# Parallel routed rotary attention and per-unit MLP block with residual

A Trainium2 kernel in raw Bass, and a series of changes to it. Each change is traced through the code, then its result is given.

The kernel runs 32 batches of 256 tokens, with a prologue and a `steps` body of 16 head steps per batch that is unrolled for the first and last batch and looped by pairs between. Each engine has its own queue: sync issues the loads, stores and the `place` copies, tensor does projections, scores and mixing, scalar evacuates PSUM and evaluates exponentials and sines, vector does routing, masking and softmax scaling, and gpsimd adds rotated halves and slot sums. The work of batch b + 1 (norm, routing, position tables, gate) is spread over the head steps of batch b, and the output of batch b - 1 is finished at k == 3. Many buffers have two halves chosen by batch, head or head-pair parity. Counting semaphores, with thresholds computed from the batch and head number, order the reuse of SBUF and PSUM.

## The inputs

The reference program's inputs, by name, type and shape:

~~~text
L0_attn_x: float32 [32, 256, 128]
L0_attn_wq: float32 [128, 1024]
L0_attn_wk: float32 [128, 256]
L0_attn_wv: float32 [128, 256]
L0_attn_wr: float32 [128, 64]
L0_attn_wo: float32 [1024, 128]
L0_ffn_Win: float32 [128, 64]
L0_ffn_bin_: float32 [64]
L0_ffn_W1: float32 [64, 16]
L0_ffn_b1: float32 [64, 16]
L0_ffn_W2: float32 [64, 16]
L0_ffn_b2: float32 [64]
L0_ffn_Wout: float32 [64, 128]
L0_ffn_bout: float32 [128]
~~~

## The kernel

This version passes the check below.

~~~python
import concourse.bass as bass
from concourse import mybir
from contextlib import ExitStack
import numpy as np
B, N, E = 32, 256, 128
NH, NKV, D, ND = 16, 4, 64, 4
HP = NH // 2
NB = N // 128
F = D // 2
M, INNER = 64, 16
SCALE = float(D) ** -0.5
BIG = 1.0e9
EPS = 1.0e-5
ROUND = 12582912.0
TURN = 6.283185
C_ID, C_TRI, C_BEFORE, C_FREQ, C_COLS = 0, 128, 256, 384, 385
def shape_constants():
    c = np.zeros((128, C_COLS), np.float32)
    row, col = np.arange(128)[:, None], np.arange(128)[None, :]
    c[:, C_ID:C_ID + 128] = row == col
    c[:, C_TRI:C_TRI + 128] = np.where(col > row, -BIG, 0.0)
    c[:, C_BEFORE:C_BEFORE + 128] = row < col
    freq = 1.0 / 10000.0 ** (np.arange(0, D, 2, dtype=np.float64) / D)
    c[:, C_FREQ] = (freq / (2 * np.pi)).astype(np.float32)[np.arange(128) % F]
    return c
def routed_attention_block(nc, x, wq, wk, wv, wr, wo, Win, bin_, W1, b1, W2, b2, Wout, bout, consts, out):
    fp32, bf16 = mybir.dt.float32, mybir.dt.bfloat16
    ALU, ACT, AX = mybir.AluOpType, mybir.ActivationFunctionType, mybir.AxisListType
    ctx = ExitStack()
    with ctx:
        def sb(name, shape, dt=fp32):
            return ctx.enter_context(nc.sbuf_tensor(name, shape, dt))
        def sem(name):
            return ctx.enter_context(nc.semaphore(name))
        cst = sb("cst", [128, C_COLS])
        ident = cst[:, C_ID:C_ID + 128]
        ident_bf = sb("ident_bf", [128, 128], bf16)
        before_bf = sb("before_bf", [128, 128], bf16)
        ones_bf = sb("ones_bf", [128, 128], bf16)
        causal0 = sb("causal0", [128, 2, 128])
        causal1 = sb("causal1", [128, 2, 256])
        quarter = sb("quarter", [128, 1])
        eps = sb("eps", [128, 1])
        wq_sb = sb("wq_sb", [128, NH * D])
        wq_rot = sb("wq_rot", [128, NH * D])
        wk_two = sb("wk_two", [128, NKV, 2, D])
        wk_rot = sb("wk_rot", [128, NKV, 2, D])
        wv_sb = sb("wv_sb", [128, NKV * D])
        wr_sb = sb("wr_sb", [128, NH * ND])
        wo_sb = sb("wo_sb", [128, HP, E])
        win_sb = sb("win_sb", [128, M])
        wout_sb = sb("wout_sb", [128, NB, E])
        bin_sb = sb("bin_sb", [128, 1])
        b2_sb = sb("b2_sb", [128, 1])
        w1_sb = sb("w1_sb", [128, INNER])
        b1_sb = sb("b1_sb", [128, INNER])
        w2_sb = sb("w2_sb", [128, INNER])
        bout_sb = sb("bout_sb", [128, E])
        mean = sb("mean", [128, B * NB])
        rstd = sb("rstd", [128, B * NB])
        va, vb, vc = (sb(n, [128, B * NB]) for n in ("va", "vb", "vc"))
        x_ln = sb("x_ln", [128, 2, NB, E])
        x_res = sb("x_res", [128, 2, NB, E])
        xn = sb("xn", [128, NB, E])
        xnT = sb("xnT", [128, 2, N])
        lg = sb("lg", [128, NB * NH, ND])
        ge0 = sb("ge0", [128, NB * NH, 3])
        ge1 = sb("ge1", [128, NB * NH, 2])
        ge2 = sb("ge2", [128, NB * NH, 1])
        win = sb("win", [128, NB * NH, ND])
        mem = sb("mem", [128, NB * NH, ND])
        mem_bf = sb("mem_bf", [128, NB * NH, ND], bf16)
        low = sb("low", [128, NB * NH, 1])
        slot = sb("slot", [128, 2, NB * NH, ND])
        sel = sb("sel", [128, NB * NH, 2, ND])
        sv = sb("sv", [128, NB * NH, 2])
        se = sb("se", [128, NB * NH, 2])
        smax = sb("smax", [128, NB * NH, 1])
        ssum = sb("ssum", [128, NB * NH, 1])
        wslot = sb("wslot", [128, 2, NB, NH, 2])
        pos_bf = sb("pos_bf", [128, NB * NH, 2], bf16)
        code = sb("code", [64, 2, 2, 2 * N])
        turns = sb("turns", [128, 2, 2 * N])
        whole = sb("whole", [128, 2, 2 * N])
        cs = sb("cs", [128, 2, HP, 2, 2 * N])
        prod = sb("prod", [128, 2, 2, 2 * N])
        rot = sb("rot", [128, 2, 2, 2 * N])
        qk = sb("qk", [128, 2, 2, 2, 2 * N])
        neg_s = sb("neg_s", [128, 2, 3, 512])
        neg_max = sb("neg_max", [128, 2, 4])
        expd = sb("expd", [128, 2, 3, 512])
        total = sb("total", [128, 2, 4])
        recip = sb("recip", [128, 2, 4])
        coef = sb("coef", [128, 2, 4])
        sums = sb("sums", [128, 2, 768])
        probs = sb("probs", [128, 2, 384])
        probsT = sb("probsT", [128, 2, 384])
        v_sb = sb("v_sb", [128, 2, NB, NKV * D])
        yT = sb("yT", [128, HP, N])
        sT = sb("sT", [128, 128])
        hT = sb("hT", [128, 4, 128])
        gT = sb("gT", [128, 2, 128])
        part = sb("part", [128, NB, E])
        res = sb("res", [128, 2, NB, E])
        wk_in = prod[:, 0, 0, 0:NKV * D]
        st = expd[:, 0, 0, 0:B * NB * 6].rearrange("p (t c) -> p t c", c=6)
        def pb(name):
            return ctx.enter_context(nc.psum_tensor(name, [128, 512], fp32))
        p_score = [pb(f"p_score{u}") for u in range(3)]
        p_q, p_k, p_misc, p_pt, p_y = (pb(n) for n in ("p_q", "p_k", "p_misc", "p_pt", "p_y"))
        consts_in, weights_in = sem("consts_in"), sem("weights_in")
        x_all_in, norm_step, std_ready = sem("x_all_in"), sem("norm_step"), sem("std_ready")
        norm_sync, weights_made, consts_made = sem("norm_sync"), sem("weights_made"), sem("consts_made")
        zeroed, stats_read = sem("zeroed"), sem("stats_read")
        x_ln_in = [sem("x_ln_in0"), sem("x_ln_in1")]
        x_res_in = [sem("x_res_in0"), sem("x_res_in1")]
        stored = [sem("stored0"), sem("stored1")]
        xn_made, xnT_mm, xnT_made = sem("xn_made"), sem("xnT_mm"), sem("xnT_made")
        logits_mm, logits_made, sT_made = sem("logits_mm"), sem("logits_made"), sem("sT_made")
        route_step, mem_made, slot_made, slot_exp = sem("route_step"), sem("mem_made"), sem("slot_made"), sem("slot_exp")
        diff_made, wslot_made = sem("diff_made"), sem("wslot_made")
        pos_mm, pos_sel, pos_made = sem("pos_mm"), sem("pos_sel"), sem("pos_made")
        code_mm, code_made = sem("code_mm"), sem("code_made")
        v_mm, v_made = sem("v_mm"), sem("v_made")
        turn_mm, turn_made, whole_made = sem("turn_mm"), sem("turn_made"), sem("whole_made")
        frac_made, abs_made, table_made = sem("frac_made"), sem("abs_made"), sem("table_made")
        q_mm, k_mm, q_prod, k_prod = sem("q_mm"), sem("k_mm"), sem("q_prod"), sem("k_prod")
        rot_made = sem("rot_made")
        qk_in = [sem("qk_in0"), sem("qk_in1")]
        score_mm, score_neg, exp_made, slots_added = sem("score_mm"), sem("score_neg"), sem("exp_made"), sem("slots_added")
        coef_step, probs_made, pt_mm, pt_made = sem("coef_step"), sem("probs_made"), sem("pt_mm"), sem("pt_made")
        y_mm, yT_made = sem("y_mm"), sem("yT_made")
        relu_made, g_step = sem("relu_made"), sem("g_step")
        pe_waited, dve_waited = sem("pe_waited"), sem("dve_waited")
        out_mm, out_read, out_made = sem("out_mm"), sem("out_read"), sem("out_made")
        WEIGHT_LOADS = 7 + 6 * NB
        x_tok = x.rearrange("b (n p) e -> p b n e", p=128)
        out_tok = out.rearrange("b (n p) e -> p b n e", p=128)
        def wait(eng, s, value):
            if not (isinstance(value, int) and value <= 0):
                eng.wait_ge(s, value)
        def first(b):
            return isinstance(b, int) and b == 0
        def loads_of(b, par):
            return b * 8 + (16 - 8 * par)
        def body(eng, steps, prologue):
            prologue()
            steps(0, 0, True)
            with eng.Fori(0, (B - 2) // 2) as i:
                steps(i * 2 + 1, 1, True)
                steps(i * 2 + 2, 0, True)
            steps(B - 1, 1, False)
        def lagged(b, k, lag):
            g = k - lag
            if g < 0:
                return b - 1, g + NH, not first(b)
            return b, g, g < NH
        block = ctx.enter_context(nc.Block())
        @block.sync
        def _(sp):
            def load_ln(nb, par):
                wait(sp, xn_made, nb - 1)
                sp.dma_start(x_ln[:, par], x_tok[:, bass.ds(nb, 1)]).then_inc(x_ln_in[par], 16)
            def place(b, hp, par):
                H, r = b * HP + hp, hp % 2
                wait(sp, rot_made, 2 * H + 2)
                wait(sp, score_mm, 6 * H - 6)
                if hp == 0:
                    sp.wait_ge(code_made, 2 * b + 2)
                for h in range(2):
                    sp.dma_start(qk[64 * h:64 * h + 64, r, :, h, :], rot[64 * h:64 * h + 64, r]).then_inc(qk_in[r], 16)
                    head = 2 * hp + h
                    c0 = 64 - 64 * h
                    sp.dma_start(qk[c0:c0 + ND, r, :, h, :], code[ND * head:ND * head + ND, par]).then_inc(qk_in[r], 16)
            def prologue():
                sp.dma_start(cst[:, :], consts).then_inc(consts_in, 16)
                stage = cs[:, 1].rearrange("p a b c -> p (a b c)").rearrange("p (t n e) -> p t n e", t=B, n=NB)
                for q in range(4):
                    sp.dma_start(stage[:, 8 * q:8 * q + 8], x_tok[:, 8 * q:8 * q + 8]).then_inc(x_all_in, 16)
                sp.dma_start(wq_sb[:, :], wq).then_inc(weights_in, 16)
                sp.dma_start(wk_in, wk).then_inc(weights_in, 16)
                sp.dma_start(wv_sb[:, :], wv).then_inc(weights_in, 16)
                sp.dma_start(wr_sb[:, :], wr).then_inc(weights_in, 16)
                sp.dma_start(wo_sb[:, :, :], wo.rearrange("(h p) e -> p h e", p=128)).then_inc(weights_in, 16)
                sp.dma_start(win_sb[:, :], Win).then_inc(weights_in, 16)
                sp.dma_start(bout_sb[:, :], bout.rearrange("(o e) -> o e", o=1).broadcast_to([128, E])).then_inc(weights_in, 16)
                col = lambda v: v.rearrange("(m o) -> m o", o=1)
                for blk in range(NB):
                    rows = slice(64 * blk, 64 * blk + 64)
                    for dst, src in ((w1_sb, W1), (b1_sb, b1), (w2_sb, W2)):
                        sp.dma_start(dst[rows, :], src).then_inc(weights_in, 16)
                    sp.dma_start(bin_sb[rows, :], col(bin_)).then_inc(weights_in, 16)
                    sp.dma_start(b2_sb[rows, :], col(b2)).then_inc(weights_in, 16)
                load_ln(0, 0)
                sp.wait_ge(zeroed, 2)
                for blk in range(NB):
                    sp.dma_start(wout_sb[64 * blk:64 * blk + 64, blk, :], Wout).then_inc(weights_in, 16)
                place(0, 0, 0)
            def steps(b, par, more):
                for k in range(NH):
                    if k == 0 and more:
                        load_ln(b + 1, 1 - par)
                    if k == 2:
                        wait(sp, out_made, b - 1)
                        sp.dma_start(x_res[:, par], x_tok[:, bass.ds(b, 1)]).then_inc(x_res_in[par], 16)
                    if k == 6:
                        if not first(b):
                            sp.wait_ge(out_made, b)
                            sp.dma_start(out_tok[:, bass.ds(b - 1, 1)], res[:, 1 - par]).then_inc(stored[1 - par], 16)
                    if k % 2 == 0 and k < NH - 2:
                        place(b, k // 2 + 1, par)
                    if k == NH - 2 and more:
                        place(b + 1, 0, 1 - par)
            body(sp, steps, prologue)
            sp.wait_ge(out_made, B)
            sp.dma_start(out_tok[:, B - 1:B], res[:, (B - 1) % 2]).then_inc(stored[(B - 1) % 2], 16)
            sp.wait_ge(stored[0], 16 * (B // 2))
            sp.wait_ge(stored[1], 16 * (B // 2))
        @block.tensor
        def _(pe):
            mm = nc.tensor.matmul
            def transpose_x(nb, par):
                pe.wait_ge(xn_made, nb + 1)
                wait(pe, turn_made, HP * nb)
                for blk in range(NB):
                    last = nc.tensor.transpose(p_misc[:, 128 * blk:128 * blk + 128], xn[:, blk, :], ident)
                last.then_inc(xnT_mm, 1)
            def logits(nb, par):
                pe.wait_ge(xnT_made, nb + 1)
                for blk in range(NB):
                    mm(p_misc[:, 64 * blk:64 * blk + 64], xnT[:, par, 128 * blk:128 * blk + 128], wr_sb[:, :],
                       start=True, stop=True)
                for blk in range(NB):
                    last = mm(p_misc[64 * blk:64 * blk + 64, 128:256], win_sb[:, :],
                              xnT[:, par, 128 * blk:128 * blk + 128], start=True, stop=True)
                last.then_inc(logits_mm, 1)
            def values(nb, par):
                pe.wait_ge(logits_made, nb + 1)
                pe.wait_ge(sT_made, nb + 1)
                wait(pe, out_read, nb - 1)
                for blk in range(NB):
                    last = mm(p_misc[:, 256 * blk:256 * blk + 256], xnT[:, par, 128 * blk:128 * blk + 128],
                              wv_sb[:, :], start=True, stop=True)
                last.then_inc(v_mm, 1)
            def positions(nb, par):
                pe.wait_ge(mem_made, nb + 1)
                pe.wait_ge(v_made, nb + 1)
                m = mem_bf[:, :, :].rearrange("p (n h) d -> p n (h d)", n=NB)
                mm(p_misc[:, 0:64], before_bf[:, :], m[:, 0], start=True, stop=True)
                mm(p_misc[:, 64:128], ones_bf[:, :], m[:, 0], start=True, stop=False)
                mm(p_misc[:, 64:128], before_bf[:, :], m[:, 1], start=False, stop=True).then_inc(pos_mm, 1)
            def codes(nb, par):
                pe.wait_ge(slot_made, nb + 1)
                pe.wait_ge(pos_sel, nb + 1)
                pe.sem_inc(pe_waited, 1)
                for s in range(2):
                    for blk in range(NB):
                        at = 256 * s + 128 * blk
                        last = nc.tensor.transpose(p_misc[0:64, at:at + 128], slot[:, s, NH * blk:NH * blk + NH, :].rearrange("p h d -> p (h d)"), ident)
                last.then_inc(code_mm, 1)
            def turn(nb, hp):
                if hp == 0:
                    pe.wait_ge(pos_made, nb + 1)
                    pe.wait_ge(code_made, 2 * nb + 2)
                wait(pe, turn_made, HP * nb + hp)
                for s in range(2):
                    for blk in range(NB):
                        at = 256 * s + 128 * blk
                        for h in range(2):
                            one = pos_bf[:, NH * blk + 2 * hp + h, s:s + 1].broadcast_to([128, D])
                            last = mm(p_misc[64 * h:64 * h + 64, at:at + 128], one, ident_bf[:, :], start=True, stop=True)
                last.then_inc(turn_mm, 1)
            def project(b, hp, par):
                H = b * HP + hp
                pe.wait_ge(xnT_made, b + 1)
                wait(pe, q_prod, H)
                mm(p_q[:, 0:256], wq_sb[:, 128 * hp:128 * hp + 128], xnT[:, par], start=True, stop=True)
                mm(p_q[:, 256:512], wq_rot[:, 128 * hp:128 * hp + 128], xnT[:, par], start=True, stop=True).then_inc(q_mm, 1)
                if hp % 2 == 0:
                    wait(pe, k_prod, H)
                    kv = hp // 2
                    mm(p_k[:, 0:256], wk_two[:, kv].rearrange("p a d -> p (a d)"), xnT[:, par], start=True, stop=True)
                    mm(p_k[:, 256:512], wk_rot[:, kv].rearrange("p a d -> p (a d)"), xnT[:, par],
                       start=True, stop=True).then_inc(k_mm, 1)
            def scores(b, g):
                G, h, r = b * NH + g, g % 2, (g // 2) % 2
                H_in_ring = b * (HP // 2) + g // 4
                if h == 0:
                    pe.wait_ge(qk_in[r], 64 * H_in_ring + 64)
                q, key = qk[:, r, 0, h, :], qk[:, r, 1, h, :].rearrange("p (t j) -> p t j", t=2)
                wait(pe, score_neg, 3 * G - 2)
                for s in range(2):
                    last = mm(p_score[0][:, 256 * s:256 * s + 256], q[:, 256 * s:256 * s + 128], key[:, :, 0:128],
                              start=True, stop=True)
                last.then_inc(score_mm, 1)
                for s in range(2):
                    wait(pe, score_neg, 3 * G - 1 + s)
                    mm(p_score[1 + s][:, :], q[:, 256 * s + 128:256 * s + 256], key, start=True, stop=True).then_inc(score_mm, 1)
            def transpose_probs(b, g):
                G = b * NH + g
                pe.wait_ge(probs_made, G + 1)
                wait(pe, pt_made, G)
                for j in range(3):
                    last = nc.tensor.transpose(p_pt[:, 128 * j:128 * j + 128], probs[:, g % 2, 128 * j:128 * j + 128], ident)
                last.then_inc(pt_mm, 1)
            def mix_values(b, g, par):
                G, h, kv = b * NH + g, g % 2, g // (NH // NKV)
                pe.wait_ge(pt_made, G + 1)
                pe.wait_ge(v_made, b + 1)
                if h == 0:
                    wait(pe, yT_made, b * HP + g // 2)
                rows, vs = slice(64 * h, 64 * h + 64), slice(D * kv, D * kv + D)
                mm(p_y[rows, 0:256], v_sb[:, par, 0, vs], probsT[:, g % 2, 0:256], start=True, stop=False)
                mm(p_y[rows, 128:256], v_sb[:, par, 1, vs], probsT[:, g % 2, 256:384], start=False, stop=True).then_inc(y_mm, 1)
            def project_out(b, par, *bank_read):
                for s, value in bank_read:
                    pe.wait_ge(s, value)
                pe.wait_ge(yT_made, HP * b + HP)
                pe.wait_ge(g_step, INNER * (b + 1))
                for blk in range(NB):
                    o = p_misc[:, 128 * blk:128 * blk + 128]
                    for hp in range(HP):
                        mm(o, yT[:, hp, 128 * blk:128 * blk + 128], wo_sb[:, hp, :], start=(hp == 0), stop=False)
                    last = mm(o, gT[:, par, :], wout_sb[:, blk, :], start=False, stop=True)
                last.then_inc(out_mm, 1)
            def prologue():
                pe.wait_ge(consts_in, 16)
                pe.wait_ge(consts_made, 3)
                pe.wait_ge(weights_in, 16 * WEIGHT_LOADS)
                pe.wait_ge(weights_made, 5)
                transpose_x(0, 0)
                logits(0, 0)
                values(0, 0)
                positions(0, 0)
                codes(0, 0)
                for hp in range(HP):
                    turn(0, hp)
                project(0, 0, 0)
                project(0, 1, 0)
            def steps(b, par, more):
                for k in range(NH + (0 if more else 3)):
                    if k < NH:
                        scores(b, k)
                    lb, g, there = lagged(b, k, 2)
                    if there:
                        transpose_probs(lb, g)
                    lb, g, there = lagged(b, k, 3)
                    if there:
                        mix_values(lb, g, par if k >= 3 else 1 - par)
                    if k < NH and k % 2 == 1:
                        hp = (k + 3) // 2
                        if hp < HP:
                            project(b, hp, par)
                        elif more:
                            project(b + 1, hp - HP, 1 - par)
                    if more and k == 0:
                        transpose_x(b + 1, 1 - par)
                    if more and k == 1:
                        logits(b + 1, 1 - par)
                    if k == 3 and not first(b):
                        project_out(b - 1, 1 - par, *(((logits_made, b + 2), (sT_made, b + 2)) if more else ((turn_made, HP * B),)))
                    if more and k == 3:
                        values(b + 1, 1 - par)
                        positions(b + 1, 1 - par)
                    if more and k == 5:
                        codes(b + 1, 1 - par)
                    if more and 6 <= k < 10:
                        turn(b + 1, 2 * (k - 6))
                        turn(b + 1, 2 * (k - 6) + 1)
            body(pe, steps, prologue)
            project_out(B - 1, (B - 1) % 2, (out_read, B - 1))
        @block.scalar
        def _(act):
            fn = nc.scalar.activation
            def keep_xT(nb, par):
                act.wait_ge(xnT_mm, nb + 1)
                wait(act, q_mm, HP * (nb - 1))
                fn(xnT[:, par], p_misc[:, 0:256], ACT.Copy).then_inc(xnT_made, 1)
            def keep_logits(nb):
                act.wait_ge(logits_mm, nb + 1)
                wait(act, wslot_made, nb)
                wait(act, relu_made, INNER * nb)
                fn(lg[:, :, :].rearrange("p a d -> p (a d)"), p_misc[:, 0:128], ACT.Copy).then_inc(logits_made, 1)
                fn(sT[:, :], p_misc[:, 128:256], ACT.Identity, bias=bin_sb[:, 0:1]).then_inc(sT_made, 1)
            def keep_values(nb, par):
                act.wait_ge(v_mm, nb + 1)
                wait(act, y_mm, NH * (nb - 1))
                fn(v_sb[:, par].rearrange("p n d -> p (n d)"), p_misc[:, :], ACT.Copy).then_inc(v_made, 1)
            def slot_exps(nb):
                act.wait_ge(diff_made, nb + 1)
                wait(act, wslot_made, nb)
                fn(se[:, :, :], sv[:, :, :], ACT.Exp).then_inc(slot_exp, 1)
            def keep_codes(nb, par):
                act.wait_ge(code_mm, nb + 1)
                for r in range(2):
                    wait(act, qk_in[r], 64 * (HP // 2) * (nb - 1))
                fn(code[:, par, 0, :], p_misc[0:64, :], ACT.Copy, scale=-1.0, bias=1.0).then_inc(code_made, 1)
                fn(code[:, par, 1, :], p_misc[0:64, :], ACT.Copy, scale=-BIG).then_inc(code_made, 1)
            def keep_turns(nb, hp):
                act.wait_ge(turn_mm, HP * nb + hp + 1)
                wait(act, frac_made, HP * nb + hp - 1)
                fn(turns[:, hp % 2], p_misc[:, :], ACT.Copy, scale=cst[:, C_FREQ:C_FREQ + 1]).then_inc(turn_made, 1)
            def trig(nb, par):
                act.wait_ge(abs_made, HP * (nb + 1))
                act.wait_ge(frac_made, HP * (nb + 1))
                cos, sin = cs[:, par, :, 0, :], cs[:, par, :, 1, :]
                fn(cos, cos, ACT.Sin, bias=quarter[:, 0:1], scale=-TURN).then_inc(table_made, 1)
                fn(sin, sin, ACT.Sin, scale=TURN).then_inc(table_made, 1)
            def relus(nb, js):
                for j in js:
                    act.wait_ge(sT_made, nb + 1)
                    wait(act, g_step, INNER * nb + j - 3)
                    fn(hT[:, j % 4], sT[:, :], ACT.Relu, bias=b1_sb[:, j:j + 1], scale=w1_sb[:, j:j + 1]).then_inc(relu_made, 1)
            def exps(b, g):
                G, r = b * NH + g, g % 2
                act.wait_ge(score_neg, 3 * G + 1)
                wait(act, slots_added, 2 * G - 3)
                wait(act, probs_made, G - 1)
                for s in range(2):
                    last = fn(expd[:, r, 0, 256 * s:256 * s + 256], neg_s[:, r, 0, 256 * s:256 * s + 256], ACT.Exp,
                              bias=neg_max[:, r, s:s + 1], scale=-1.0, accum_out=total[:, r, s:s + 1])
                last.then_inc(exp_made, 1)
                wait(act, slots_added, 2 * G - 2)
                for s in range(2):
                    act.wait_ge(score_neg, 3 * G + 2 + s)
                    fn(expd[:, r, 1 + s, :], neg_s[:, r, 1 + s, :], ACT.Exp, bias=neg_max[:, r, 2 + s:3 + s], scale=-1.0,
                       accum_out=total[:, r, 2 + s:3 + s]).then_inc(exp_made, 1)
            def keep_probsT(b, g):
                G = b * NH + g
                act.wait_ge(pt_mm, G + 1)
                wait(act, y_mm, G - 1)
                fn(probsT[:, g % 2], p_pt[:, 0:384], ACT.Copy).then_inc(pt_made, 1)
            def keep_yT(b, hp):
                act.wait_ge(y_mm, 2 * (b * HP + hp) + 2)
                wait(act, out_mm, b)
                fn(yT[:, hp], p_y[:, 0:256], ACT.Copy).then_inc(yT_made, 1)
            def prologue():
                act.wait_ge(norm_sync, 1)
                fn(vc[:, :], vb[:, :], ACT.Sqrt, bias=eps[:, 0:1]).then_inc(std_ready, 1)
                keep_xT(0, 0)
                keep_logits(0)
                keep_values(0, 0)
                slot_exps(0)
                keep_codes(0, 0)
                for hp in range(HP):
                    keep_turns(0, hp)
                trig(0, 0)
                relus(0, range(INNER))
            def steps(b, par, more):
                for k in range(NH + (0 if more else 3)):
                    lb, g, there = lagged(b, k, 1)
                    if there:
                        exps(lb, g)
                    lb, g, there = lagged(b, k, 2)
                    if there:
                        keep_probsT(lb, g)
                    lb, g, there = lagged(b, k, 3)
                    if there and g % 2 == 1:
                        keep_yT(lb, g // 2)
                    if not more:
                        continue
                    if k == 0:
                        keep_xT(b + 1, 1 - par)
                    if k == 1:
                        keep_logits(b + 1)
                    if k == 3:
                        keep_values(b + 1, 1 - par)
                        slot_exps(b + 1)
                    if k == 5:
                        keep_codes(b + 1, 1 - par)
                    if 6 <= k < 10:
                        keep_turns(b + 1, 2 * (k - 6))
                        keep_turns(b + 1, 2 * (k - 6) + 1)
                    if k == 11:
                        trig(b + 1, 1 - par)
                    if 12 <= k:
                        relus(b + 1, range(4 * (k - 12), 4 * (k - 12) + 4))
            body(act, steps, prologue)
        @block.vector
        def _(dve):
            tt, ts, stt = nc.vector.tensor_tensor, nc.vector.tensor_scalar, nc.vector.scalar_tensor_tensor
            lgv = lg[:, :, :]
            def norm(nb, par):
                dve.wait_ge(x_ln_in[par], loads_of(nb, par))
                wait(dve, xnT_mm, nb)
                for blk in range(NB):
                    t = nb * NB + blk
                    last = ts(xn[:, blk, :], x_ln[:, par, blk, :], mean[:, bass.ds(t, 1)], rstd[:, bass.ds(t, 1)],
                              ALU.subtract, ALU.mult)
                last.then_inc(xn_made, 1)
            def route(nb, par, part):
                STEPS = 12
                count = [0 if part == 0 else 10]
                def step(ins):
                    count[0] += 1
                    ins.then_inc(route_step, 1)
                    dve.wait_ge(route_step, nb * STEPS + count[0])
                if part == 0:
                    dve.wait_ge(logits_made, nb + 1)
                    wait(dve, pos_mm, nb)
                    wait(dve, code_mm, nb)
                    l = lambda a, b_: lgv[:, :, a:b_]
                    tt(ge0[:, :, :], l(0, 1).broadcast_to([128, NB * NH, 3]), l(1, 4), ALU.is_ge)
                    tt(ge1[:, :, :], l(1, 2).broadcast_to([128, NB * NH, 2]), l(2, 4), ALU.is_ge)
                    step(tt(ge2[:, :, :], l(2, 3), l(3, 4), ALU.is_ge))
                    tt(win[:, :, 0:1], ge0[:, :, 0:1], ge0[:, :, 1:2], ALU.add)
                    tt(win[:, :, 1:2], ge1[:, :, 0:1], ge1[:, :, 1:2], ALU.add)
                    step(tt(win[:, :, 2:4], ge0[:, :, 1:3], ge1[:, :, :], ALU.add))
                    tt(win[:, :, 0:1], win[:, :, 0:1], ge0[:, :, 2:3], ALU.add)
                    tt(win[:, :, 1:2], win[:, :, 1:2], ge0[:, :, 0:1], ALU.subtract)
                    tt(win[:, :, 2:3], win[:, :, 2:3], ge2[:, :, :], ALU.subtract)
                    step(tt(win[:, :, 3:4], win[:, :, 3:4], ge2[:, :, :], ALU.add))
                    for n, (op, bound) in enumerate(((ALU.is_ge, 2.0), (ALU.is_ge, 1.0), (ALU.is_le, 0.0), (ALU.is_le, 1.0))):
                        last = ts(mem[:, :, n:n + 1], win[:, :, n:n + 1], bound, None, op)
                    step(last)
                    nc.vector.tensor_copy(mem_bf[:, :, :], mem[:, :, :]).then_inc(mem_made, 1)
                    nc.vector.tensor_copy(slot[:, 0, :, 0:1], mem[:, :, 0:1])
                    tt(slot[:, 0, :, 1:2], mem[:, :, 1:2], mem[:, :, 0:1], ALU.is_gt)
                    step(tt(low[:, :, :], mem[:, :, 0:1], mem[:, :, 1:2], ALU.add))
                    step(tt(slot[:, 0, :, 2:3], mem[:, :, 2:3], low[:, :, :], ALU.is_gt))
                    step(tt(slot[:, 1], mem[:, :, :], slot[:, 0], ALU.subtract))
                    ins = tt(sel[:, :, 0, :], slot[:, 0], lgv, ALU.mult)
                    ins.then_inc(slot_made, 1)
                    step(tt(sel[:, :, 1, :], slot[:, 1], lgv, ALU.mult))
                    step(nc.vector.tensor_reduce(sv[:, :, :], sel[:, :, :, :], AX.X, ALU.add))
                    step(tt(smax[:, :, :], sv[:, :, 0:1], sv[:, :, 1:2], ALU.max))
                    assert count[0] == 10
                    tt(sv[:, :, :], sv[:, :, :], smax[:, :, :].broadcast_to([128, NB * NH, 2]), ALU.subtract).then_inc(diff_made, 1)
                else:
                    dve.wait_ge(slot_exp, nb + 1)
                    step(tt(ssum[:, :, :], se[:, :, 0:1], se[:, :, 1:2], ALU.add))
                    step(nc.vector.reciprocal(ssum[:, :, :], ssum[:, :, :]))
                    w = wslot[:, par].rearrange("p n h s -> p (n h) s")
                    tt(w, se[:, :, :], ssum[:, :, :].broadcast_to([128, NB * NH, 2]), ALU.mult).then_inc(wslot_made, 1)
                    dve.wait_ge(pos_mm, nb + 1)
                    pos = p_misc[:, 0:128].rearrange("p (a d) -> p a d", d=ND)
                    tt(sel[:, :, 0, :], pos, slot[:, 0], ALU.mult)
                    tt(sel[:, :, 1, :], pos, slot[:, 1], ALU.mult).then_inc(pos_sel, 1)
                    dve.wait_ge(pos_sel, nb + 1)
                    with nc.allow_low_precision(reason="positions are integers below 256, exact in bf16"):
                        nc.vector.tensor_reduce(pos_bf[:, :, :], sel[:, :, :, :], AX.X, ALU.add).then_inc(pos_made, 1)
            def rounds(nb, hp):
                dve.wait_ge(turn_made, HP * nb + hp + 1)
                wait(dve, frac_made, HP * nb + hp - 1)
                ts(whole[:, hp % 2], turns[:, hp % 2], ROUND, -ROUND, ALU.add, ALU.add).then_inc(whole_made, 1)
            def absolutes(nb, par, hp):
                dve.wait_ge(frac_made, HP * nb + hp + 1)
                stt(cs[:, par, hp, 0, :], cs[:, par, hp, 1, :], -1.0, cs[:, par, hp, 1, :], ALU.mult, ALU.max).then_inc(abs_made, 1)
            def rotate(b, hp, par):
                H = b * HP + hp
                dve.wait_ge(table_made, 2 * b + 2)
                table = cs[:, par, hp].rearrange("p c (s i) -> p c s i", s=2)
                for what, (bank, mm_done, n, prod_done) in enumerate(((p_q, q_mm, H + 1, q_prod),
                                                                      (p_k, k_mm, b * (HP // 2) + hp // 2 + 1, k_prod))):
                    dve.wait_ge(mm_done, n)
                    wait(dve, rot_made, 2 * H - 1 + what)
                    for c in range(2):
                        last = tt(prod[:, what, c].rearrange("p (s i) -> p s i", s=2),
                                  bank[:, 256 * c:256 * c + 256].rearrange("p (o i) -> p o i", o=1).broadcast_to([128, 2, N]),
                                  table[:, c], ALU.mult)
                    last.then_inc(prod_done, 1)
            def negate(b, g):
                G, r = b * NH + g, g % 2
                ttr = nc.vector.tensor_tensor_reduce
                dve.wait_ge(score_mm, 3 * G + 1)
                wait(dve, exp_made, 3 * G - 5)
                dve.sem_inc(dve_waited, 1)
                for s in range(2):
                    cols = slice(256 * s, 256 * s + 256)
                    last = ttr(out=neg_s[:, r, 0, cols], in0=p_score[0][:, cols], in1=causal0[:, :, :].rearrange("p t j -> p (t j)"),
                               scale=-SCALE, scalar=3.0e38, op0=ALU.add, op1=ALU.min, accum_out=neg_max[:, r, s:s + 1])
                last.then_inc(score_neg, 1)
                for s in range(2):
                    dve.wait_ge(score_mm, 3 * G + 2 + s)
                    wait(dve, exp_made, 3 * G - 4 + s)
                    dve.sem_inc(dve_waited, 1)
                    ttr(out=neg_s[:, r, 1 + s, :], in0=p_score[1 + s][:, :], in1=causal1[:, :, :].rearrange("p t j -> p (t j)"),
                        scale=-SCALE, scalar=3.0e38, op0=ALU.add, op1=ALU.min,
                        accum_out=neg_max[:, r, 2 + s:3 + s]).then_inc(score_neg, 1)
            def combine(b, g, par):
                G, r = b * NH + g, g % 2
                dve.wait_ge(exp_made, 3 * G + 3)
                nc.vector.reciprocal(recip[:, r], total[:, r]).then_inc(coef_step, 1)
                dve.wait_ge(coef_step, 4 * G + 1)
                tt(coef[:, r].rearrange("p (n s) -> p n s", n=NB), wslot[:, par, :, g, :],
                   recip[:, r].rearrange("p (n s) -> p n s", n=NB), ALU.mult).then_inc(coef_step, 1)
                dve.wait_ge(coef_step, 4 * G + 2)
                dve.wait_ge(slots_added, 2 * G + 2)
                wait(dve, pt_mm, G - 1)
                p0, p1 = probs[:, r, 0:128], probs[:, r, 128:384]
                ts(p0, sums[:, r, 0:128], coef[:, r, 0:1], None, ALU.mult).then_inc(coef_step, 1)
                ts(p1, sums[:, r, 256:512], coef[:, r, 2:3], None, ALU.mult).then_inc(coef_step, 1)
                dve.wait_ge(coef_step, 4 * G + 3)
                stt(p0, sums[:, r, 128:256], coef[:, r, 1:2], p0, ALU.mult, ALU.add)
                dve.wait_ge(coef_step, 4 * G + 4)
                stt(p1, sums[:, r, 512:768], coef[:, r, 3:4], p1, ALU.mult, ALU.add).then_inc(probs_made, 1)
            def gate(nb, par, js):
                for j in js:
                    dve.wait_ge(relu_made, INNER * nb + j + 1)
                    if j == 0:
                        wait(dve, out_mm, nb - 1)
                        ts(gT[:, par], hT[:, 0], w2_sb[:, 0:1], b2_sb[:, 0:1], ALU.mult, ALU.add).then_inc(g_step, 1)
                    else:
                        dve.wait_ge(g_step, INNER * nb + j)
                        stt(gT[:, par], hT[:, j % 4], w2_sb[:, j:j + 1], gT[:, par], ALU.mult, ALU.add).then_inc(g_step, 1)
            def finish(b, par):
                dve.wait_ge(out_mm, b + 1)
                dve.wait_ge(x_res_in[par], loads_of(b, par))
                wait(dve, stored[par], loads_of(b, par) - 16)
                tt(part[:, :, :], p_misc[:, 0:256].rearrange("p (n e) -> p n e", n=NB), x_res[:, par], ALU.add).then_inc(out_read, 1)
                dve.wait_ge(out_read, b + 1)
                for blk in range(NB):
                    last = tt(res[:, par, blk, :], part[:, blk, :], bout_sb[:, :], ALU.add)
                last.then_inc(out_made, 1)
            def prologue():
                dve.wait_ge(consts_in, 16)
                for dst, src in ((ident_bf, ident), (before_bf, cst[:, C_BEFORE:C_BEFORE + 128])):
                    nc.vector.tensor_copy(dst[:, :], src).then_inc(consts_made, 1)
                nc.vector.memset(ones_bf[:, :], 1.0).then_inc(consts_made, 1)
                nc.vector.memset(quarter[:, :], float(np.pi / 2))
                nc.vector.memset(eps[:, :], EPS)
                nc.vector.memset(causal1[:, :, 0:128], 0.0)
                nc.vector.memset(slot[:, :, :, :], 0.0)
                tri = cst[:, C_TRI:C_TRI + 128]
                for t in range(2):
                    nc.vector.tensor_copy(causal0[:, t], tri)
                    nc.vector.tensor_copy(causal1[:, t, 128:256], tri)
                dve.wait_ge(x_all_in, 64)
                stage = cs[:, 1].rearrange("p a b c -> p (a b c)")
                with dve.Fori(0, B * NB // 8) as i:
                    for t in range(8):
                        tile = i * 8 + t
                        nc.vector.bn_stats(st[:, bass.ds(tile, 1), :].rearrange("p a b -> p (a b)"),
                                           stage[:, bass.ds(tile * 128, 128)]).then_inc(stats_read, 1)
                dve.wait_ge(stats_read, B * NB)
                c = [0]
                def step(ins):
                    c[0] += 1
                    ins.then_inc(norm_step, 1)
                    dve.wait_ge(norm_step, c[0])
                me, m2e, mo, m2o = st[:, :, 1], st[:, :, 2], st[:, :, 4], st[:, :, 5]
                tt(va[:, :], me, mo, ALU.subtract)
                step(tt(vb[:, :], m2e, m2o, ALU.add))
                step(tt(va[:, :], va[:, :], va[:, :], ALU.mult))
                step(tt(mean[:, :], me, mo, ALU.add))
                step(ts(mean[:, :], mean[:, :], 0.5, None, ALU.mult))
                step(stt(va[:, :], va[:, :], E / 4.0, vb[:, :], ALU.mult, ALU.add))
                ts(vb[:, :], va[:, :], 1.0 / E, None, ALU.mult).then_inc(norm_sync, 1)
                dve.wait_ge(norm_sync, 1)
                step(ts(va[:, :], vb[:, :], EPS, None, ALU.add))
                dve.wait_ge(std_ready, 1)
                step(nc.vector.reciprocal(rstd[:, :], vc[:, :]))
                step(tt(vb[:, :], rstd[:, :], rstd[:, :], ALU.mult))
                step(tt(vb[:, :], vb[:, :], va[:, :], ALU.mult))
                step(ts(vb[:, :], vb[:, :], -0.5, 1.5, ALU.mult, ALU.add))
                step(tt(rstd[:, :], rstd[:, :], vb[:, :], ALU.mult))
                norm(0, 0)
                route(0, 0, 0)
                route(0, 0, 1)
                for hp in range(HP):
                    rounds(0, hp)
                    if hp >= 1:
                        absolutes(0, 0, hp - 1)
                absolutes(0, 0, HP - 1)
                rotate(0, 0, 0)
                dve.wait_ge(weights_in, 16 * WEIGHT_LOADS)
                gate(0, 0, range(INNER))
            def steps(b, par, more):
                for k in range(NH + (0 if more else 2)):
                    lb, g, there = lagged(b, k, 2)
                    if there:
                        combine(lb, g, par if k >= 2 else 1 - par)
                    if k < NH and k % 2 == 0:
                        hp = (k + 2) // 2
                        if hp < HP:
                            rotate(b, hp, par)
                        elif more:
                            rotate(b + 1, 0, 1 - par)
                    if k < NH:
                        negate(b, k)
                    if k == 3 and not first(b):
                        finish(b - 1, 1 - par)
                    if not more:
                        continue
                    if k == 0:
                        norm(b + 1, 1 - par)
                    if k == 1:
                        route(b + 1, 1 - par, 0)
                    if k == 4:
                        route(b + 1, 1 - par, 1)
                    if 6 <= k < 10:
                        rounds(b + 1, 2 * (k - 6))
                        rounds(b + 1, 2 * (k - 6) + 1)
                    if 7 <= k < 11:
                        absolutes(b + 1, 1 - par, 2 * (k - 7))
                        absolutes(b + 1, 1 - par, 2 * (k - 7) + 1)
                    if 12 <= k:
                        gate(b + 1, 1 - par, range(4 * (k - 12), 4 * (k - 12) + 4))
            body(dve, steps, prologue)
            finish(B - 1, (B - 1) % 2)
        @block.gpsimd
        def _(pool):
            tt = nc.gpsimd.tensor_tensor
            def part_turns(nb, par, hp):
                pool.wait_ge(whole_made, HP * nb + hp + 1)
                wait(pool, k_prod, HP * (nb - 1))
                tt(cs[:, par, hp, 1, :], turns[:, hp % 2], whole[:, hp % 2], ALU.subtract).then_inc(frac_made, 1)
            def add_rotated(b, hp):
                H, r = b * HP + hp, hp % 2
                wait(pool, qk_in[r], 64 * (b * (HP // 2) + hp // 2))
                for what, prod_done in enumerate((q_prod, k_prod)):
                    pool.wait_ge(prod_done, H + 1)
                    tt(rot[:, r, what], prod[:, what, 0], prod[:, what, 1], ALU.add).then_inc(rot_made, 1)
            def add_slots(b, g):
                G, r = b * NH + g, g % 2
                pool.wait_ge(exp_made, 3 * G + 1)
                wait(pool, probs_made, G - 1)
                e = expd[:, r, 0].rearrange("p (s t j) -> p s t j", s=2, t=2)
                tt(sums[:, r, 0:256].rearrange("p (s j) -> p s j", s=2), e[:, :, 0], e[:, :, 1], ALU.add).then_inc(slots_added, 1)
                pool.wait_ge(exp_made, 3 * G + 3)
                tt(sums[:, r, 256:768].rearrange("p (s j) -> p s j", s=2), expd[:, r, 1:3, 0:256], expd[:, r, 1:3, 256:512],
                   ALU.add).then_inc(slots_added, 1)
            def prologue():
                nc.gpsimd.memset(wout_sb[:, :, :], 0.0).then_inc(zeroed, 1)
                nc.gpsimd.memset(qk[:, :, :, :, :], 0.0).then_inc(zeroed, 1)
                pool.wait_ge(weights_in, 16 * WEIGHT_LOADS)
                halves = lambda t: t.rearrange("p (h c f) -> p h c f", c=2, f=F)
                q_from, q_to = halves(wq_sb[:, :]), halves(wq_rot[:, :])
                nc.gpsimd.tensor_scalar(q_to[:, :, 0], q_from[:, :, 1], -1.0, None, ALU.mult).then_inc(weights_made, 1)
                nc.gpsimd.tensor_copy(q_to[:, :, 1], q_from[:, :, 0]).then_inc(weights_made, 1)
                k_from = halves(wk_in)
                both = lambda v: v.rearrange("p h (o f) -> p h o f", o=1).broadcast_to([128, NKV, 2, v.shape[-1]])
                nc.gpsimd.tensor_copy(wk_two[:, :, :, :], both(wk_in.rearrange("p (h d) -> p h d", h=NKV))).then_inc(weights_made, 1)
                nc.gpsimd.tensor_scalar(wk_rot[:, :, :, 0:F], both(k_from[:, :, 1]), -1.0, None, ALU.mult).then_inc(weights_made, 1)
                nc.gpsimd.tensor_copy(wk_rot[:, :, :, F:D], both(k_from[:, :, 0])).then_inc(weights_made, 1)
                for hp in range(HP):
                    part_turns(0, 0, hp)
                add_rotated(0, 0)
            def steps(b, par, more):
                for k in range(NH + (0 if more else 1)):
                    if k < NH and k % 2 == 0:
                        hp = (k + 2) // 2
                        if hp < HP:
                            add_rotated(b, hp)
                        elif more:
                            add_rotated(b + 1, 0)
                    lb, g, there = lagged(b, k, 1)
                    if there:
                        add_slots(lb, g)
                    if more and 6 <= k < 10:
                        part_turns(b + 1, 1 - par, 2 * (k - 6))
                        part_turns(b + 1, 1 - par, 2 * (k - 6) + 1)
            body(pool, steps, prologue)
_INS = ["L0_attn_x", "L0_attn_wq", "L0_attn_wk", "L0_attn_wv", "L0_attn_wr", "L0_attn_wo", "L0_ffn_Win", "L0_ffn_bin_",
        "L0_ffn_W1", "L0_ffn_b1", "L0_ffn_W2", "L0_ffn_b2", "L0_ffn_Wout", "L0_ffn_bout"]
def kernel(**inputs):
    import numpy as _np
    import concourse.bacc as _bacc
    from concourse import mybir as _mybir
    from concourse.bass_utils import run_bass_kernel_spmd as _run
    nc = _bacc.Bacc("TRN2", target_bir_lowering=False, num_devices=1)
    arrays, args = {}, []
    for name in _INS:
        a = _np.ascontiguousarray(inputs[name])
        arrays[f"in_{name}_dram"] = a
        args.append(nc.dram_tensor(f"in_{name}_dram", a.shape, _mybir.dt.from_np(a.dtype), kind="ExternalInput").ap())
    arrays["shape_constants"] = shape_constants()
    args.append(nc.dram_tensor("shape_constants", (128, C_COLS), _mybir.dt.float32, kind="ExternalInput").ap())
    args.append(nc.dram_tensor("out_0_dram", (B, N, E), _mybir.dt.float32, kind="ExternalOutput").ap())
    routed_attention_block(nc, *args)
    r = _run(nc, [arrays], core_ids=[0])
    return r.results[0]["out_0_dram"]
~~~

## The check

Each version is built for the chip and then run in the instruction-level simulator with its race detector on. The run must end, and the outputs must be finite and agree with the reference within bounds. A version can fail by a data race (a PSUM bank conflict among them), a semaphore race, a deadlock, NaN or inf, wrong values, a read of memory that it has not written, or a refusal by the build. The simulator fills memory that was never written with NaN and refuses most reads of bytes that still belong to an earlier tile.

## Change 1, to the kernel above

~~~diff
--- before.py
+++ after.py
@@ -606,7 +606,6 @@
             def finish(b, par):
                 dve.wait_ge(out_mm, b + 1)
                 dve.wait_ge(x_res_in[par], loads_of(b, par))
-                wait(dve, stored[par], loads_of(b, par) - 16)
                 tt(part[:, :, :], p_misc[:, 0:256].rearrange("p (n e) -> p n e", n=NB), x_res[:, par], ALU.add).then_inc(out_read, 1)
                 dve.wait_ge(out_read, b + 1)
                 for blk in range(NB):
~~~

The change removes from `finish` the wait on `stored[par]` that stood before `res[:, par]` is written again. Two things are to be checked: whether the store of batch b - 2 out of `res[:, par]` is complete, by some remaining chain of waits, before `finish` writes that half, and whether the closing waits on `stored[0]` and `stored[1]` still cover every output store.

The sync queue stores batch b - 2 from `res[:, par]` at k == 6 of batch b - 1 and loads batch b into `x_res[:, par]` at k == 2 of batch b, so the load is queued behind the store. Both have 128 partitions outermost and are split over all 16 DMA engines. The Trainium skill's page "DMA: Bandwidth & Descriptors" states that a completion increment lands only after every earlier write from its engine. `dve.wait_ge(x_res_in[par], loads_of(b, par))` needs 16 * (b // 2 + 1), the full count of that load. On every engine the store has therefore been written out, and `res[:, par]` read, before `finish` overwrites it. Batches 0 and 1 have no earlier store from their half.

The steps store batches 0 to 30 and the tail stores batch 31, which makes 16 stores of each parity. Each adds 16, so `16 * (B // 2)`, or 256, is reached on either semaphore only when its last store is complete. The removed line only read these counts.

Verdict: it passes the check.

Result: the version passed the check.

## Change 2, on top of change 1

~~~diff
--- before.py
+++ after.py
@@ -666,9 +666,8 @@
                 gate(0, 0, range(INNER))
             def steps(b, par, more):
                 for k in range(NH + (0 if more else 2)):
-                    lb, g, there = lagged(b, k, 2)
-                    if there:
-                        combine(lb, g, par if k >= 2 else 1 - par)
+                    if k < NH:
+                        negate(b, k)
                     if k < NH and k % 2 == 0:
                         hp = (k + 2) // 2
                         if hp < HP:
~~~

The change replaces the `combine` call at the top of the vector engine's step loop with a `negate` call, leaving the later `negate` call in place. Two things are to be checked: whether `probs_made` still receives the increments that `transpose_probs` waits for, and whether `score_neg` still rises by exactly three per head, as `scores` and `exps` count it.

`probs_made` is raised by the last `stt` of `combine`, and the replaced lines held the call to it. `transpose_probs(0, 0)`, at k == 2 on the tensor engine, waits for an increment that is no longer issued, so the program would also stall there.

`negate` raises `score_neg` three times and now runs twice per head, so the count rises by six. The trouble is met earlier, at k == 0 of batch 0. The first call writes `neg_s[:, 0, 0, 0:256]`. Then `rotate(0, 1, 0)` waits on `table_made`, `q_mm`, `k_mm` and `rot_made`, all reached by work that does not depend on that write; `rot_made` 2 comes from `add_rotated(0, 0)`. The second call waits for `score_mm` 1, already passed, skips `exp_made` because 3 * G - 5 is -5, and writes the same columns.

No wait covers completion of the first write, so the two writes of `neg_s` race. Both calls use the same scores, so for this pair alone a chip would store equal values.

Verdict: it fails with a data race.

Result: the version failed with a data race.

~~~text
RaceCondition: Single-core race (core 0)
WRITE(neg_s) without proper synchronization with prior op WRITE(neg_s) which is DVE instruction #158, but this WRITE is only synchronized with DVE instructions through #156.
Prior Instruction I-4957 : DVE TENSOR_TENSOR_REDUCE_ADD_MIN out=[dt.float32@neg_s_set:[[3072, 128], [1, 256]], dt.float32@neg_max_set:[[8, 128], [1, 1]]] in=[dt.float32@p_score0_set:[[512, 128], [1, 256]], dt.float32@causal0_set:[[256, 128], [1, 256]], 300000000000000000000000000000000000000, -0.125] isa_opcode=174 verify=True op_name=TENSOR_TENSOR_REDUCE_ADD_MIN rd1_en=True subdim=0 shape=CustomDveShape.TTSS imm2=0.0 row=1 perf_max=0 stateful=False 
[cut]
~~~

## Change 3, to the kernel above

~~~diff
--- before.py
+++ after.py
@@ -192,6 +192,7 @@
                     sp.dma_start(bin_sb[rows, :], col(bin_)).then_inc(weights_in, 16)
                     sp.dma_start(b2_sb[rows, :], col(b2)).then_inc(weights_in, 16)
                 load_ln(0, 0)
+                sp.dma_start(x_res[:, 0], x_tok[:, 0:1]).then_inc(x_res_in[0], 16)
                 sp.wait_ge(zeroed, 2)
                 for blk in range(NB):
                     sp.dma_start(wout_sb[64 * blk:64 * blk + 64, blk, :], Wout).then_inc(weights_in, 16)
@@ -207,6 +208,10 @@
                         if not first(b):
                             sp.wait_ge(out_made, b)
                             sp.dma_start(out_tok[:, bass.ds(b - 1, 1)], res[:, 1 - par]).then_inc(stored[1 - par], 16)
+                        if more:
+                            if not first(b):
+                                sp.wait_ge(stored[1 - par], loads_of(b - 1, 1 - par))
+                            sp.dma_start(x_res[:, 1 - par], x_tok[:, bass.ds(b + 1, 1)]).then_inc(x_res_in[1 - par], 16)
                     if k % 2 == 0 and k < NH - 2:
                         place(b, k // 2 + 1, par)
                     if k == NH - 2 and more:
@@ -471,10 +476,10 @@
                     if 6 <= k < 10:
                         keep_turns(b + 1, 2 * (k - 6))
                         keep_turns(b + 1, 2 * (k - 6) + 1)
-                    if k == 11:
+                    if k == 10:
                         trig(b + 1, 1 - par)
-                    if 12 <= k:
-                        relus(b + 1, range(4 * (k - 12), 4 * (k - 12) + 4))
+                    if 11 <= k < 15:
+                        relus(b + 1, range(4 * (k - 11), 4 * (k - 11) + 4))
             body(act, steps, prologue)
         @block.vector
         def _(dve):
~~~

The change adds early loads of `x_res` in the prologue and at k == 6, keeps the load at k == 2, and moves `trig` and `relus` one step earlier. Two things are to be checked: whether the `x_res_in` and `stored` waits order every `x_res` load against the read in `finish`, and whether `abs_made` and `g_step` can still reach the values the moved calls await.

Each batch is now loaded into `x_res[:, par]` twice, with the same rows. `x_res_in[par]` gains 32 per batch while `finish` asks for 16 * (b // 2 + 1), which older loads meet from batch 2 on. `finish` also waits for `out_mm` b + 1. That needs `yT_made` 8 * b + 8, hence `scores(b, 14)`, hence `qk_in[1]` at 256 * (b + 1), counting the copies of `place(b, 7, par)`, queued behind both loads. The 64-partition copies among them, from `rot`, use all 16 DMA engines, and the Trainium skill's page "DMA: Bandwidth & Descriptors" states that an increment lands after every earlier write from its engine. Both loads have landed. Each load is issued after `out_made` b - 1, past the previous read; the `stored` threshold is the full count of the store just queued. The second load of a batch follows the `score_mm` wait of `place(b, 0, par)`, whose scores need copies queued behind the first load; for batch 0 it follows `rot_made` 2, which needs the `wout_sb` loads queued behind the first.

`trig` at k == 10 needs `absolutes` from the vector engine's k == 10, which needs `exps` only through head 8, issued at k == 9. `relus` at k == 12 need the gates of vector step 12, fed by `relus` of k == 11; steps 13 and 14 trail equally.

Verdict: it passes the check.

Result: the version passed the check.

## Change 4, on top of change 3

~~~diff
--- before.py
+++ after.py
@@ -201,9 +201,6 @@
                 for k in range(NH):
                     if k == 0 and more:
                         load_ln(b + 1, 1 - par)
-                    if k == 2:
-                        wait(sp, out_made, b - 1)
-                        sp.dma_start(x_res[:, par], x_tok[:, bass.ds(b, 1)]).then_inc(x_res_in[par], 16)
                     if k == 6:
                         if not first(b):
                             sp.wait_ge(out_made, b)
@@ -437,7 +434,8 @@
                 fn(probsT[:, g % 2], p_pt[:, 0:384], ACT.Copy).then_inc(pt_made, 1)
             def keep_yT(b, hp):
                 act.wait_ge(y_mm, 2 * (b * HP + hp) + 2)
-                wait(act, out_mm, b)
+                if hp == 0:
+                    wait(act, out_mm, b)
                 fn(yT[:, hp], p_y[:, 0:256], ACT.Copy).then_inc(yT_made, 1)
             def prologue():
                 act.wait_ge(norm_sync, 1)
@@ -611,7 +609,6 @@
             def finish(b, par):
                 dve.wait_ge(out_mm, b + 1)
                 dve.wait_ge(x_res_in[par], loads_of(b, par))
-                wait(dve, stored[par], loads_of(b, par) - 16)
                 tt(part[:, :, :], p_misc[:, 0:256].rearrange("p (n e) -> p n e", n=NB), x_res[:, par], ALU.add).then_inc(out_read, 1)
                 dve.wait_ge(out_read, b + 1)
                 for blk in range(NB):
@@ -743,15 +740,15 @@
                 add_rotated(0, 0)
             def steps(b, par, more):
                 for k in range(NH + (0 if more else 1)):
+                    lb, g, there = lagged(b, k, 1)
+                    if there:
+                        add_slots(lb, g)
                     if k < NH and k % 2 == 0:
                         hp = (k + 2) // 2
                         if hp < HP:
                             add_rotated(b, hp)
                         elif more:
                             add_rotated(b + 1, 0)
-                    lb, g, there = lagged(b, k, 1)
-                    if there:
-                        add_slots(lb, g)
                     if more and 6 <= k < 10:
                         part_turns(b + 1, 1 - par, 2 * (k - 6))
                         part_turns(b + 1, 1 - par, 2 * (k - 6) + 1)
~~~

The change drops the k == 2 load of `x_res` and the `stored` wait in `finish`, limits the `out_mm` wait in `keep_yT` to hp == 0, and puts `add_slots` before `add_rotated`. Two things are to be checked: whether `x_res_in` now implies that the earlier store from `res[:, par]` has finished, and whether the new gpsimd order closes no cycle of waits.

The prologue loads batch 0 and k == 6 of batch b - 1 loads batch b, so `x_res_in[par]` gains 16 per batch and reaches `loads_of(b, par)` only with batch b's load. Before issuing it, sync waits for `stored[1 - par]`, in that step the semaphore of batch b's parity, at the full count through the store of batch b - 2. The wait on `x_res_in[par]` in `finish` therefore stands behind that store. Batches 0 and 1 follow no store from their half. From batch 2 on, the same step also waits for `out_made` b - 1, past the previous read of `x_res[:, par]`. The `keep_yT` calls of hp 1 to 7 follow that of hp 0 on the scalar queue, so its `out_mm` wait holds them too.

At even k, gpsimd runs `add_slots` for head k - 1, then `add_rotated` for pair k // 2 + 1. The first needs `exps` at scalar step k, `negate` at vector step k - 1 and scores of pair k // 2 - 1, which was rotated and placed two even steps earlier. Its `probs_made` wait needs `combine` of head k - 3, at vector step k - 1. The new pair is first read by head k + 2, so `add_slots` needs nothing queued behind it. Sync's wait at k == 6 needs `finish` at vector step 3, whose scores use pair 1, placed at k == 0. No circle closes.

Verdict: it passes the check.

Result: the version passed the check.
